# A change to a kernel

A Trainium2 kernel in raw Bass. Each change is traced through the code before it is run; then its result is given, and at the end why.

## The kernel

This version passes the check below. Parts that the changes do not touch are left out, as marked.

~~~python
from contextlib import ExitStack
import numpy as np
import concourse.bass as bass
from concourse import mybir
F32 = mybir.dt.float32
F32R = mybir.dt.float32r
I32 = mybir.dt.int32
ACT = mybir.ActivationFunctionType
ALU = mybir.AluOpType
AX_X = mybir.AxisListType.X
P = 128
N = 4096
D = 128
TILES = N // P
BLOCK = 1024
BLOCKS = N // BLOCK
BT = BLOCK // P
PAIRS = TILES // 2
BANK = 512
HALVES = BLOCK // BANK
HALF = BT // 2
UNIT = 2 * BLOCK
SLOTS = 8
HI_BUFS, LO_BUFS = 4, 4
LAYER_UNITS = BLOCKS * PAIRS
PLAIN = 4
assert PLAIN % HI_BUFS == 0 and PLAIN % LO_BUFS == 0 and PLAIN <= SLOTS
LN_EPS = 1e-5
MIN_NORM = 1e-15
BALL = float(np.float32(1.0 - 1e-5))
ATANH_CLIP = float(np.float32(1.0 - 1e-7))
ATANH_BALL = float(0.5 * (np.log1p(np.float64(np.float32(BALL))) - np.log1p(-np.float64(np.float32(BALL)))))
SERIES_BELOW = 0.2
SERIES = [1.0 / (2 * k + 1) for k in range(1, 6)]
ORDER0 = list(range(PAIRS // 2, PAIRS)) + list(range(PAIRS // 2))
ORDER1 = list(range(PAIRS))
assert SLOTS == PAIRS // 2
W0T, W0, W1_SELF, W1_AGG, EYE, CENTER, CONSTS = range(7)
def two_layers(nc, x, x_t, adj_units, consts, bias0, bias1, out):
    with ExitStack() as ctx:
        def sb(name, shape, dt=F32):
            return ctx.enter_context(nc.sbuf_tensor(name, shape, dt))
        def sem(name):
            return ctx.enter_context(nc.semaphore(name))
# ... lines 45 to 48 left out
        h_rows = sb("h_rows", [P, TILES, D])
# ... lines 50 to 56 left out
        b0_row = sb("b0_row", [P, D])
        b1_row = sb("b1_row", [P, D])
        ones = sb("ones", [P, P])
        b0_sq = sb("b0_sq", [P, 1])
        w0t_v = sb("w0t_v", [P, D + 1])
        bs = sb("bs", [P, 8])
        bn6 = sb("bn6", [P, TILES, 6])
        mv = sb("mv", [P, TILES, 2])
        S = 40
        sc = sb("sc", [P, S, TILES])
        row_sums = sb("row_sums", [P, TILES, 2])
        root_tmp = sb("root_tmp", [P, 3, TILES])
        ps_ = sb("ps_", [P, 16, BT])
        half_b = sb("half_b", [P, 2, BT])
        mhalf_b = sb("mhalf_b", [P, BT])
        psum = ctx.enter_context(nc.psum_tensor("psum", [P, 8, BANK], F32))
        turned = psum[:, 4:6, :].rearrange("p a b -> p (a b)")
# ... lines 74 to 78 left out
        made = sem("made")
        setup_v = sem("setup_v")
# ... lines 81 to 87 left out
        kept = sem("kept")
        reduced = sem("reduced")
        row_v = sem("row_v")
        row_a = sem("row_a")
# ... lines 92 to 104 left out
        last_p = sem("last_p")
        stored = sem("stored")
        ident = cst[:, EYE, :]
        def ring_pair(slot):
            return ring[:, slot, :]
        xt_sb = ring[:, 6:8, :].rearrange("p a b -> p (a b)")
        ut = [ring[:, 5, i * BLOCK:(i + 1) * BLOCK] for i in range(2)]
        ut_sq = [ring[:, 4, i * BLOCK:(i + 1) * BLOCK] for i in range(2)]
        mx_sq = [buf[:, i * HALF:(i + 1) * HALF, :] for buf in (tmp_a, tmp_b) for i in range(2)]
        MX_SQ_BUFS = len(mx_sq)
# ... lines 115 to 119 left out
        def _(sp):
            x_tiles = x.rearrange("(t p) d -> p t d", p=P)
            sp.dma_start(cst[:, :, :], consts).then_inc(const_loaded, 16)
            sp.dma_start(b0_col[:, :], bias0.rearrange("(d a) -> d a", a=1)).then_inc(const_loaded, 16)
            sp.dma_start(b0_row[:, :], bias0.rearrange("(a d) -> a d", a=1).broadcast_to([P, D])).then_inc(const_loaded, 16)
            sp.dma_start(b1_row[:, :], bias1.rearrange("(a d) -> a d", a=1).broadcast_to([P, D])).then_inc(const_loaded, 16)
            for c in range(BLOCKS):
                sp.dma_start(xt_sb[:, c * BLOCK:(c + 1) * BLOCK], x_t[:, c * BLOCK:(c + 1) * BLOCK]).then_inc(xt_loaded[c], 16)
                sp.dma_start(x_rows[:, c * BT:(c + 1) * BT, :], x_tiles[:, c * BT:(c + 1) * BT, :]).then_inc(x_loaded[c], 16)
            def load(slot, unit):
                sp.dma_start(ring_pair(slot), adj_units[unit]).then_inc(slot_loaded[slot], 16)
            for u in range(4):
                load(u, ORDER0[u])
            sp.wait_ge(projected, 2 * BLOCKS)
            for u in range(4, SLOTS):
                load(u, ORDER0[u])
            for u in range(SLOTS, PAIRS):
                if u - SLOTS < PLAIN:
                    sp.wait_ge(unit_done, u - SLOTS + 1)
                else:
                    sp.wait_ge(lo_ready, u - SLOTS + 1 - PLAIN)
                load(u % SLOTS, ORDER0[u])
            with sp.Fori(1, BLOCKS) as b:
                for u in range(PAIRS):
                    sp.wait_ge(lo_ready, b * PAIRS + (u - SLOTS + 1 - PLAIN))
                    load(u % SLOTS, b * PAIRS + ORDER0[u])
            for u in range(SLOTS, PAIRS):
                sp.wait_ge(lo_ready, LAYER_UNITS + u - SLOTS + 1 - PLAIN)
                load(u % SLOTS, (BLOCKS - 1) * PAIRS + u)
            with sp.Fori(1, BLOCKS) as b:
                for u in range(PAIRS):
                    sp.wait_ge(lo_ready, b * PAIRS + (LAYER_UNITS + u - SLOTS + 1 - PLAIN))
                    load(u % SLOTS, b * (-PAIRS) + ((BLOCKS - 1) * PAIRS + u))
        @block.gpsimd
        def _(pool):
            nc.gpsimd.memset(ones[:, :], 1.0).then_inc(made, 1)
            nc.gpsimd.memset(half_b[:, :, :], 0.5).then_inc(made, 1)
            nc.gpsimd.memset(mhalf_b[:, :], -0.5).then_inc(made, 1)
            pool.wait_ge(made, 3)
            pool.wait_ge(setup_v, 3)
            nc.gpsimd.tensor_tensor(bs[:, 1:2], bs[:, 0:1], half_b[:, 0, 0:1], ALU.pow).then_inc(setup_g, 1)
            with pool.Fori(1, BLOCKS + 1) as b:
                pool.wait_ge(post_a, (b - 1) * POST_A + POSTA["sums"])
                nc.gpsimd.tensor_tensor(ps_[:, 2:4, :], ps_[:, 0:2, :], half_b[:, :, :], ALU.pow).then_inc(post_g, 1)
                pool.wait_ge(post_v, (b - 1) * POST_V + POSTV["var"])
                nc.gpsimd.tensor_tensor(ps_[:, 12, :], ps_[:, 11, :], mhalf_b[:, :], ALU.pow).then_inc(post_g, 1)
        @block.tensor
        def _(pe):
            pe.wait_ge(const_loaded, 64)
            pe.wait_ge(made, 3)
            pe.wait_ge(setup_v, 1)
            nc.tensor.matmul(setup_ps[:, 0:1], cst[:, W0, :], b0_col[:, :], start=True, stop=True)
            nc.tensor.matmul(setup_ps[:, 1:2], ones[:, :], b0_sq[:, :], start=True, stop=True).then_inc(setup_p, 1)
            pe.wait_ge(setup_v, 3)
            def center(c):
                pe.wait_ge(xt_loaded[c], 16)
                if c >= 2:
                    pe.wait_ge(relued, c - 1)
                for h in range(HALVES):
                    q = slice(h * BANK, (h + 1) * BANK)
                    mm = nc.tensor.matmul(cen[c % 2][:, q], cst[:, CENTER, :], xt_sb[:, c * BLOCK + h * BANK:c * BLOCK + (h + 1) * BANK],
                                          start=True, stop=True)
                mm.then_inc(centered, 1)
            def project(m):
                c, first = m // 2, m % 2 * HALF
                if m == 0:
                    pe.wait_ge(setup_v, 3)
                if m % 2 == 0:
                    pe.wait_ge(relued, c + 1)
                if m >= 2:
                    pe.wait_ge(kept, 3 * (m - 2) + 2)
                for t in range(first, first + HALF):
                    nc.tensor.matmul(mx_all[:, t, 0:D + 1], ut[c % 2][:, t * P:(t + 1) * P], w0t_v[:, :], start=True, stop=True)
                if m % 2 == 0:
                    pe.wait_ge(squared, c + 1)
                for t in range(first, first + HALF):
                    mm = nc.tensor.matmul(mx_all[:, t, D + 1:D + 2], ut_sq[c % 2][:, t * P:(t + 1) * P], ones[:, 0:1], start=True, stop=True)
# ... lines 197 to 204 left out
            def multiply(n0, b, order, feat_waits, hooks, plain=0):
                acc0 = (b % 2) * HALVES
                for u, k in enumerate(order):
                    if u in hooks:
                        hooks[u]()
                    if u < plain and 2 * k in [first for first, _ in GROUPS]:
                        pe.wait_ge(tangent, [first for first, _ in GROUPS].index(2 * k) + 1)
                    if k in feat_waits:
                        pe.wait_ge(feat_hi_ready, feat_waits[k])
                        pe.wait_ge(feat_lo_ready, feat_waits[k])
                    if u < plain:
                        pe.wait_ge(slot_loaded[u], 16)
                        for e in range(2):
                            for h in range(HALVES):
                                mm = nc.tensor.matmul(psum[:, acc0 + h, :], h_rows[:, 2 * k + e, :],
                                                      ring[:, u, e * BLOCK + h * BANK:e * BLOCK + (h + 1) * BANK],
                                                      start=(u == 0 and e == 0), stop=False)
                        mm.then_inc(unit_done, 1)
                        continue
                    hb, lb = u % HI_BUFS, u % LO_BUFS
                    for part, ready, buf in (("hi", hi_ready, adj_hi[:, hb, :]), ("lo", lo_ready, adj_lo[:, lb, :])):
                        pe.wait_ge(ready, n0 + (u + 1 - PLAIN))
                        for e in range(2):
                            for w in ((feat_hi, feat_lo) if part == "hi" else (feat_hi,)):
                                for h in range(HALVES):
                                    mm = nc.tensor.matmul(psum[:, acc0 + h, :], w[:, 2 * k + e, :],
                                                          buf[:, e * BLOCK + h * BANK:e * BLOCK + (h + 1) * BANK],
                                                          start=(plain == 0 and u == 0 and part == "hi" and e == 0 and w is feat_hi),
                                                          stop=(u == PAIRS - 1 and part == "lo" and e == 1))
                    mm.then_inc(unit_done, 1)
            def turn(src, waits):
                for s, v in waits:
                    pe.wait_ge(s, v)
                for t in range(BT):
                    mm = nc.tensor.transpose(turned[:, t * P:(t + 1) * P], src[:, t, :], ident)
                mm.then_inc(turn_done, 1)
            pe.wait_ge(kept, 3 * 2 * BLOCKS - 1)
            multiply(0, 0, ORDER0, {first // 2: g + 1 for g, (first, _) in enumerate(FEATS[:-1])}, {}, plain=PLAIN)
            pe.wait_ge(feat_hi_ready, len(FEATS))
            pe.wait_ge(feat_lo_ready, len(FEATS))
            with pe.Fori(1, BLOCKS) as b:
                multiply(b * PAIRS, b, ORDER0, {}, {
                    1: lambda: turn(tmp_a, [(acc_read, b)])})
            multiply(LAYER_UNITS, 0, ORDER1, {c * BT // 2: NG + c + 1 for c in range(BLOCKS)}, {
                1: lambda: turn(tmp_a, [(acc_read, BLOCKS)])})
            def last_products(n):
                pe.wait_ge(last_a, 2 * n)
                for t in range(BT):
                    nc.tensor.matmul(prod[:, t * D:(t + 1) * D], tmp_b[:, t, :], cst[:, W1_SELF, :], start=True, stop=False)
                    mm = nc.tensor.matmul(prod[:, t * D:(t + 1) * D], tmp_a[:, t, :], cst[:, W1_AGG, :], start=False, stop=True)
                mm.then_inc(last_p, 1)
# ... lines 256 to 262 left out
        def _(act):
            def split_hi(n, u, slot, loads, first=False):
                if loads is not None:
                    act.wait_ge(slot_loaded[slot], loads * 16)
                if not first:
                    act.wait_ge(unit_done, n - HI_BUFS + 1)
                nc.scalar.activation(adj_hi[:, u % HI_BUFS, :], ring_pair(slot), ACT.Copy).then_inc(hi_ready, 1)
            act.wait_ge(setup_v, 4)
            nc.scalar.activation(bs[:, 3:4], bs[:, 2:3], ACT.Tanh).then_inc(setup_a, 1)
            for c in range(BLOCKS + 1):
                if c < BLOCKS:
# ... lines 274 to 277 left out
                if c:
                    for m in (2 * c - 2, 2 * c - 1):
                        here, tiles = slice(m % 2 * HALF, (m % 2 + 1) * HALF), slice(m * HALF, (m + 1) * HALF)
                        act.wait_ge(projected, m + 1)
                        nc.scalar.activation(h_rows[:, tiles, :], mx_all[:, here, 0:D], ACT.Copy).then_inc(kept, 1)
                        nc.scalar.activation(row_sums[:, tiles, :], mx_all[:, here, D:D + 2], ACT.Copy).then_inc(kept, 1)
                        act.wait_ge(kept, 3 * m + 1)
                        if m >= MX_SQ_BUFS:
                            act.wait_ge(reduced, m - MX_SQ_BUFS + 1)
                        nc.scalar.activation(mx_sq[m % MX_SQ_BUFS], h_rows[:, tiles, :], ACT.Square).then_inc(kept, 1)
            act.wait_ge(row_v, ROW["ln1_in"])
            nc.scalar.activation(sc[:, 9, :], sc[:, 8, :], ACT.Ln).then_inc(row_a, 1)
            act.wait_ge(row_v, ROW["tanh_in"])
            nc.scalar.activation(sc[:, 11, :], sc[:, 10, :], ACT.Tanh).then_inc(row_a, 1)
            for u in range(PLAIN, PLAIN + PRE_SPLIT):
                split_hi(u, u, u, 1, first=True)
            act.wait_ge(row_v, ROW["ln2_in"])
            nc.scalar.activation(sc[:, 13, :], sc[:, 12, :], ACT.Ln).then_inc(row_a, 1)
            def copy_acc(count_before, dst, b):
                act.wait_ge(unit_done, count_before)
                acc = psum[:, ((b - 1) % 2) * HALVES:((b - 1) % 2) * HALVES + HALVES, :] if isinstance(b, int) else \
                    psum[:, bass.ds(((b + 1) % 2) * HALVES, HALVES), :]
                return nc.scalar.activation(dst[:, :, :].rearrange("p t d -> p (t d)"), acc.rearrange("p a b -> p (a b)"), ACT.Copy)
            for u in range(PLAIN + PRE_SPLIT, PAIRS + 1):
                if u in FEAT_AT:
                    f = FEAT_AT[u]
                    rows = slice(*FEATS[f])
                    act.wait_ge(tangent, FEAT_TANGENTS[f])
                    nc.scalar.activation(feat_hi[:, rows, :], h_rows[:, rows, :], ACT.Copy).then_inc(feat_hi_ready, 1)
                if u < PAIRS:
                    split_hi(u, u, u % SLOTS, u // SLOTS + 1, first=(u < PLAIN + HI_BUFS))
            nc.scalar.activation(bs[:, 7:8], bs[:, 2:3], ACT.Tanh).then_inc(setup_a, 1)
            def post(b, step):
                base = (b - 1) * POST_A
# ... lines 312 to 319 left out
                elif step == 2:
                    nc.scalar.activation(tmp_c[:, :, :].rearrange("p t d -> p (t d)"), turned, ACT.Relu).then_inc(post_a, 1)
                elif step == 3:
                    act.wait_ge(post_a, base + 2)
# ... lines 324 to 326 left out
                elif step == 4:
                    act.wait_ge(post_v, (b - 1) * POST_V + POSTV["tanh_in"])
                    nc.scalar.activation(ps_[:, 8, :], ps_[:, 7, :], ACT.Tanh).then_inc(post_a, 1)
                elif step == 5:
                    act.wait_ge(post_v, (b - 1) * POST_V + POSTV["shift"])
# ... lines 332 to 336 left out
            POST_AT = {3: 0, 5: 1, 6: 2, 7: 3, 11: 4}
            def layer0_block(b, finish_before):
                for u in range(PAIRS):
                    if u == 1 and finish_before:
                        post(b - 1, 5)
                    if u in POST_AT:
                        post(b, POST_AT[u])
                    split_hi(b * PAIRS + u, u, u % SLOTS, b * 2 + (u // SLOTS + 1))
# ... lines 345 to 347 left out
            def feat_split(c):
                rows = slice(c * BT, (c + 1) * BT)
                act.wait_ge(post_a, (c + 1) * POST_A)
                act.wait_ge(unit_done, LAYER_UNITS - PAIRS + ORDER0.index((c + 1) * BT // 2 - 1) + 1)
                nc.scalar.activation(feat_hi[:, rows, :], h_rows[:, rows, :], ACT.Copy).then_inc(feat_hi_ready, 1)
            PRE = 2 * BLOCKS
            for u in range(PAIRS):
# ... lines 355 to 361 left out
            def last(b, step):
                if step == 0:
                    copy_acc(b * PAIRS + LAYER_UNITS, tmp_a, b).then_inc(last_a, 1)
                elif step == 1:
                    act.wait_ge(turn_done, b + BLOCKS)
                    nc.scalar.activation(tmp_b[:, :, :].rearrange("p t d -> p (t d)"), turned, ACT.Copy).then_inc(last_a, 1)
                else:
                    act.wait_ge(last_v, (b - 1) * LAST_V + LASTV["y"])
                    act.dma_start(out_blocks[b * -1 + BLOCKS], tmp_c[:, :, :]).then_inc(stored, 16)
            out_blocks = out.rearrange("(g t p) d -> g p t d", p=P, t=BT)
            LAST_AT = {3: 0, 5: 1, 11: 2}
# ... lines 373 to 381 left out
        def _(dve):
            V = nc.vector
            def steps(s, names):
                state = {"n": 0}
                def done(ins, name=None):
                    ins.then_inc(s, 1)
                    state["n"] += 1
                    if name:
                        assert names[name] == state["n"], (name, state["n"])
                    return state["n"]
                return done
            def split_lo(n, u, slot, first=False):
                dve.wait_ge(hi_ready, n + (1 - PLAIN))
                if not first:
                    dve.wait_ge(unit_done, n - LO_BUFS + 1)
                V.tensor_tensor(adj_lo[:, u % LO_BUFS, :], ring_pair(slot), adj_hi[:, u % HI_BUFS, :].bitcast(F32),
                                ALU.subtract).then_inc(lo_ready, 1)
            dve.wait_ge(const_loaded, 64)
            V.tensor_tensor(b0_sq[:, :], b0_col[:, :], b0_col[:, :], ALU.mult).then_inc(setup_v, 1)
            dve.wait_ge(setup_p, 1)
            V.tensor_copy(w0t_v[:, D:D + 1], setup_ps[:, 0:1])
            V.tensor_copy(w0t_v[:, 0:D], cst[:, W0T, :]).then_inc(setup_v, 1)
            V.tensor_copy(bs[:, 0:1], setup_ps[:, 1:2]).then_inc(setup_v, 1)
            dve.wait_ge(setup_g, 1)
            V.tensor_scalar(bs[:, 2:3], bs[:, 1:2], MIN_NORM, None, ALU.max).then_inc(setup_v, 1)
            dve.wait_ge(setup_a, 1)
            V.tensor_scalar(bs[:, 4:5], bs[:, 3:4], BALL, None, ALU.min).then_inc(setup_v, 1)
            dve.wait_ge(setup_v, 5)
            V.reciprocal(bs[:, 5:6], bs[:, 2:3]).then_inc(setup_v, 1)
            V.tensor_tensor(bs[:, 6:7], bs[:, 4:5], bs[:, 4:5], ALU.mult).then_inc(setup_v, 1)
            dve.wait_ge(setup_v, 6)
            V.tensor_tensor(bs[:, 0:1], bs[:, 4:5], bs[:, 5:6], ALU.mult).then_inc(setup_v, 1)
            cb, y2 = bs[:, 0:1], bs[:, 6:7]
            dve.wait_ge(setup_v, 8)
            done = steps(row_v, ROW)
            MB = row_sums[:, :, 0]
            def square_ut(c):
                dve.wait_ge(relued, c + 1)
                if c >= 2:
                    dve.wait_ge(projected, 2 * (c - 1))
                V.tensor_tensor(ut_sq[c % 2], ut[c % 2], ut[c % 2], ALU.mult).then_inc(squared, 1)
            def aggregate(c):
                dve.wait_ge(row_v, ROW[f"bn{c}"])
                for t in range(c * BT, (c + 1) * BT):
                    i = V.bn_aggr(mv[:, t, :], bn6[:, t, :])
                if c == BLOCKS - 1:
                    done(i, "aggr")
                    dve.wait_ge(row_v, ROW["aggr"])
                    done(V.tensor_scalar(sc[:, 0, :], mv[:, :, 1], LN_EPS, None, ALU.add), "var")
            square_ut(0)
            square_ut(1)
            for c in range(BLOCKS):
# ... lines 434 to 440 left out
                for m in (2 * c, 2 * c + 1):
                    dve.wait_ge(kept, 3 * m + 3)
                    V.tensor_reduce(sc[:, 2, m * HALF:(m + 1) * HALF], mx_sq[m % MX_SQ_BUFS], AX_X, ALU.add).then_inc(reduced, 1)
                if c + 2 < BLOCKS:
                    square_ut(c + 2)
                if c < BLOCKS - 1:
                    aggregate(c)
            dve.wait_ge(reduced, 2 * BLOCKS)
            dve.wait_ge(kept, 3 * 2 * BLOCKS)
            done(V.tensor_copy(sc[:, 1, :], row_sums[:, :, 1]), "sums")
            def r(i):
                return sc[:, i, :]
            def need(n):
                dve.wait_ge(row_v, n)
            def artanh(w, ratio, t, ln_name, ln_out, ln_count):
                done(V.tensor_scalar(r(t), r(w), -1.0, 1.0, ALU.mult, ALU.add))
                n = done(V.tensor_tensor(r(t + 3), r(w), r(w), ALU.mult))
                need(n)
                n = done(V.reciprocal(r(t + 1), r(t)))
                need(n)
                done(V.scalar_tensor_tensor(out=r(ratio), in0=r(w), scalar=1.0, in1=r(t + 1), op0=ALU.add, op1=ALU.mult), ln_name)
                n = done(V.tensor_scalar(r(t + 2), r(t + 3), SERIES[-1], None, ALU.mult))
                for co in SERIES[-2::-1]:
                    need(n)
                    n = done(V.scalar_tensor_tensor(out=r(t + 2), in0=r(t + 2), scalar=co, in1=r(t + 3), op0=ALU.add, op1=ALU.mult))
                need(n)
                done(V.tensor_scalar(r(t + 1), r(w), SERIES_BELOW, None, ALU.is_ge))
                n = done(V.scalar_tensor_tensor(out=r(t + 3), in0=r(t + 2), scalar=1.0, in1=r(w), op0=ALU.add, op1=ALU.mult))
                need(n)
                dve.wait_ge(row_a, ln_count)
                n = done(V.scalar_tensor_tensor(out=r(t), in0=r(ln_out), scalar=0.5, in1=r(t + 3), op0=ALU.mult, op1=ALU.subtract))
                need(n)
                n = done(V.tensor_tensor(r(t + 2), r(t), r(t + 1), ALU.mult))
                need(n)
                n = done(V.tensor_tensor(r(t + 4), r(t + 2), r(t + 3), ALU.add))
                need(n)
            def root(v, out_inv, out_root, shape):
                y, a = out_inv, root_tmp[:, 0:shape, :]
                i = done(V.tensor_scalar(a.bitcast(I32), v.bitcast(I32), 1, None, ALU.logical_shift_right))
                need(i)
                i = done(V.tensor_scalar(y.bitcast(I32), a.bitcast(I32), -1, 0x5F3759DF, ALU.mult, ALU.add))
                for _ in range(3):
                    need(i)
                    i = done(V.scalar_tensor_tensor(out=a, in0=y, scalar=-0.5, in1=v, op0=ALU.mult, op1=ALU.mult))
                    need(i)
                    i = done(V.tensor_tensor(a, a, y, ALU.mult))
                    need(i)
                    i = done(V.scalar_tensor_tensor(out=y, in0=a, scalar=1.5, in1=y, op0=ALU.add, op1=ALU.mult))
                need(i)
                if out_root is not None:
                    done(V.tensor_tensor(out_root[0], out_root[1], out_root[2], ALU.mult), out_root[3])
            need(ROW["sums"])
            root(sc[:, 0:3, :], sc[:, 3:6, :], (sc[:, 4:6, :], sc[:, 1:3, :], sc[:, 4:6, :], "roots"), 3)
            need(ROW["roots"])
            RSTD, UN, MN_ = r(3), r(4), r(5)
            done(V.tensor_tensor(r(15), UN, RSTD, ALU.mult))
            n = done(V.tensor_tensor(r(16), MN_, RSTD, ALU.mult))
            need(n)
            done(V.tensor_scalar(r(17), r(15), MIN_NORM, None, ALU.max))
            done(V.tensor_scalar(r(18), r(16), MIN_NORM, None, ALU.max))
            n = done(V.tensor_scalar(r(19), r(15), MIN_NORM, ATANH_CLIP, ALU.max, ALU.min))
            need(n)
            done(V.reciprocal(r(20), r(17)))
            n = done(V.reciprocal(r(21), r(18)))
            need(n)
            done(V.tensor_tensor(r(22), r(18), r(20), ALU.mult))
            artanh(19, 8, 23, "ln1_in", 9, 1)
            done(V.tensor_tensor(r(10), r(22), r(27), ALU.mult), "tanh_in")
            n = done(V.tensor_tensor(r(28), RSTD, r(21), ALU.mult))
            need(n)
            n = done(V.tensor_tensor(r(29), r(28), MB, ALU.mult))
            dve.wait_ge(row_a, 2)
            n = done(V.tensor_scalar(r(30), r(11), BALL, None, ALU.min))
            need(n)
            PN = r(30)
            done(V.tensor_tensor(r(31), PN, PN, ALU.mult))
            done(V.scalar_tensor_tensor(out=r(15), in0=r(29), scalar=cb, in1=PN, op0=ALU.mult, op1=ALU.mult))
            n = done(V.tensor_tensor(r(32), r(28), PN, ALU.mult))
            need(n)
            done(V.tensor_scalar(r(16), r(15), 2.0, 1.0, ALU.mult, ALU.add))
            n = done(V.tensor_scalar(r(17), r(31), -1.0, 1.0, ALU.mult, ALU.add))
            need(n)
            done(V.tensor_scalar(r(18), r(16), y2, None, ALU.add))
            n = done(V.scalar_tensor_tensor(out=r(20), in0=r(31), scalar=y2, in1=r(16), op0=ALU.mult, op1=ALU.add))
            need(n)
            n = done(V.tensor_scalar(r(21), r(20), MIN_NORM, None, ALU.max))
            need(n)
            n = done(V.reciprocal(r(22), r(21)))
            need(n)
            done(V.tensor_tensor(r(33), r(18), r(22), ALU.mult))
            n = done(V.tensor_tensor(r(34), r(17), r(22), ALU.mult))
            need(n)
            done(V.tensor_tensor(r(35), r(33), PN, ALU.mult))
            done(V.tensor_tensor(r(36), r(33), r(34), ALU.mult))
            done(V.tensor_scalar(r(37), r(34), y2, None, ALU.mult))
            n = done(V.tensor_scalar(r(38), r(15), 2.0, None, ALU.mult))
            need(n)
            done(V.tensor_tensor(r(16), r(35), r(35), ALU.mult))
            done(V.tensor_tensor(r(17), r(36), r(38), ALU.mult))
            n = done(V.tensor_tensor(r(18), r(37), r(34), ALU.mult))
            need(n)
            n = done(V.tensor_tensor(r(20), r(16), r(17), ALU.add))
            need(n)
            n = done(V.tensor_tensor(r(21), r(20), r(18), ALU.add))
            need(n)
            done(V.tensor_scalar(r(6), r(21), 0.0, None, ALU.max), "zn2")
            need(ROW["zn2"])
            root(sc[:, 6:7, :], sc[:, 15:16, :], (sc[:, 7, :], sc[:, 6, :], sc[:, 15, :], "zn"), 1)
            need(ROW["zn"])
            done(V.tensor_scalar(r(39), r(7), MIN_NORM, None, ALU.max))
            n = done(V.tensor_scalar(r(19), r(7), MIN_NORM, BALL, ALU.max, ALU.min))
            need(n)
            n = done(V.reciprocal(r(20), r(39)))
            artanh(19, 12, 23, "ln2_in", 13, 3)
            n = done(V.tensor_tensor(r(21), r(27), r(20), ALU.mult))
            need(n)
            done(V.tensor_tensor(r(22), r(21), r(33), ALU.mult))
            n = done(V.tensor_tensor(r(35), r(21), r(34), ALU.mult))
            need(n)
            done(V.tensor_tensor(r(36), r(22), r(32), ALU.mult))
            n = done(V.tensor_scalar(r(37), r(35), cb, None, ALU.mult))
            need(n)
            bias_part = [tmp_a, tmp_b]
            def tangent_of(g):
                rows, n = slice(*GROUPS[g]), GROUPS[g][1] - GROUPS[g][0]
                V.tensor_tensor(bias_part[g % 2][:, 0:n, :], b0_row[:, None, :].broadcast_to([P, n, D]),
                                r(37)[:, rows, None].broadcast_to([P, n, D]), ALU.mult).then_inc(row_v, 1)
                need(ROW_END + g + 1)
                for t in range(n):
                    j = GROUPS[g][0] + t
                    i = V.scalar_tensor_tensor(out=h_rows[:, j, :], in0=h_rows[:, j, :], scalar=sc[:, 36, j:j + 1],
                                               in1=bias_part[g % 2][:, t, :], op0=ALU.mult, op1=ALU.add)
                i.then_inc(tangent, 1)
            def tangent_lo(f):
                rows = slice(*FEATS[f])
                dve.wait_ge(feat_hi_ready, f + 1)
                V.tensor_tensor(feat_lo[:, rows, :], h_rows[:, rows, :], feat_hi[:, rows, :].bitcast(F32),
                                ALU.subtract).then_inc(feat_lo_ready, 1)
            ROW_END = n
            assert ROW_END == ROW["end"], ROW_END
# ... lines 581 to 592 left out
                def did(ins, count):
                    ins.then_inc(post_v, 1)
# ... lines 595 to 605 left out
                    did(V.tensor_scalar(q(7), q(10), MIN_NORM, None, ALU.max), POSTV["tanh_in"])
# ... lines 607 to 628 left out
                    did(V.tensor_scalar(q(11), mv[:, 0:BT, 1], LN_EPS, None, ALU.add), POSTV["var"])
# ... lines 630 to 633 left out
            def before_post(b, step):
                if step in (4, 5):
                    dve.wait_ge(post_v, (b - 1) * POST_V + POSTV[{4: "x", 5: "bn"}[step]])
            POST_AT = {9: 2, 11: 3, 12: 4, 13: 5, 14: 6}
# ... lines 638 to 643 left out
            def feat_split(c):
                rows = slice(c * BT, (c + 1) * BT)
                dve.wait_ge(feat_hi_ready, NG + c + 1)
                V.tensor_tensor(feat_lo[:, rows, :], h_rows[:, rows, :], feat_hi[:, rows, :].bitcast(F32),
                                ALU.subtract).then_inc(feat_lo_ready, 1)
            for u in range(PAIRS):
                split_lo(LAYER_UNITS + u, u, u % SLOTS)
# ... lines 651 to 655 left out
            def last(b, step):
                v0 = (b - 1) * LAST_V
                rows = bass.ds(b * -BT + TILES, BT) if not isinstance(b, int) else slice(TILES - b * BT, TILES - b * BT + BT)
                if step == 0:
                    V.tensor_copy(tmp_c[:, :, :], h_rows[:, rows, :]).then_inc(last_v, 1)
                else:
                    dve.wait_ge(last_p, b)
                    V.tensor_tensor(tmp_c[:, :, :], prod.rearrange("p (t d) -> p t d", d=D),
                                    b1_row[:, None, :].broadcast_to([P, BT, D]), ALU.add).then_inc(last_v, 1)
                    dve.wait_ge(last_v, v0 + 2)
                    V.scalar_tensor_tensor(out=tmp_c[:, :, :].rearrange("p t d -> p (t d)"),
                                           in0=tmp_c[:, :, :].rearrange("p t d -> p (t d)"), scalar=0.0,
                                           in1=x_rows[:, rows, :].rearrange("p t d -> p (t d)"),
                                           op0=ALU.max, op1=ALU.add).then_inc(last_v, 1)
            with dve.Fori(1, BLOCKS) as b:
                for u in range(PAIRS):
# ... lines 672 to 676 left out
                dve.wait_ge(stored, b * 16)
            last(BLOCKS, 0)
            last(BLOCKS, 1)
ROW = {"bn0": 1, "bn1": 2, "bn2": 3, "bn3": 4, "aggr": 5, "var": 6, "sums": 7, "roots": 19, "ln1_in": 31, "tanh_in": 42,
       "zn2": 66, "zn": 78, "ln2_in": 85, "end": 100}
POSTV = {"tanh_in": 6, "x": 10, "bn": 11, "var": 13, "shift": 14}
POSTA = {"sums": 3, "tanh": 4}
POST_V, POST_A = 14, 5
LASTV = {"h": 1, "y": 3}
LAST_V = 3
GROUPS = [(16, 18), (18, 24), (24, 32), (0, 8), (8, 16)]
FEATS = [(24, 32), (0, 8), (8, 16), (16, 24)]
FEAT_TANGENTS = [3, 4, 5, 2]
NG = len(FEATS)
PRE_SPLIT = 2
TANGENT_BEFORE = {4: [2], 7: [3], 9: [4]}
FEAT_LO_BEFORE = {5: [0], 8: [1], 11: [2], 13: [3]}
FEAT_AT = {8: 0, 9: 1, 11: 2, 13: 3}
KEPT_POST_ACT = {3: [0], 5: [1, 2], 6: [3], 8: [4], 11: [5]}
KEPT_FEAT_ACT = {0: [0], 3: [1], 4: [2], 11: [3]}
KEPT_POST_DVE = {7: [2], 8: [3, 4, 5], 9: [6]}
KEPT_FEAT_DVE = {0: [0], 3: [1], 4: [2], 11: [3]}
def kernel(x, adj, L0_gnn_weight, L0_gnn_bias, L1_gnn_weight, L1_gnn_bias):
    import concourse.bacc as bacc
    from concourse.bass_utils import run_bass_kernel_spmd
    x, adj, w0, w1 = (np.ascontiguousarray(a) for a in (x, adj, L0_gnn_weight, L1_gnn_weight))
# ... lines 703 to 712 left out
    args = [nc.dram_tensor(k, a.shape, mybir.dt.from_np(a.dtype), kind="ExternalInput").ap() for k, a in arrays.items()]
    args.append(nc.dram_tensor("out", (N, D), F32, kind="ExternalOutput").ap())
# ... lines 715 to 718 left out
~~~

## The check

Each version is built for the chip and then run in the instruction-level simulator with its race detector on. The run must end, and the outputs must be finite and agree with the reference within bounds. A version can fail by a data race, a semaphore race, a deadlock, NaN or inf, wrong values, a read of memory that it has not written, or a refusal by the build. The simulator fills memory that was never written with NaN and refuses most reads of bytes that still belong to an earlier tile.

## Change 1, to the kernel above

~~~diff
--- before.py
+++ after.py
@@ -30,8 +30,8 @@
 BALL = float(np.float32(1.0 - 1e-5))
 ATANH_CLIP = float(np.float32(1.0 - 1e-7))
 ATANH_BALL = float(0.5 * (np.log1p(np.float64(np.float32(BALL))) - np.log1p(-np.float64(np.float32(BALL)))))
-SERIES_BELOW = 0.2
-SERIES = [1.0 / (2 * k + 1) for k in range(1, 6)]
+SERIES_BELOW = 0.15
+SERIES = [1.0 / (2 * k + 1) for k in range(1, 4)]
 ORDER0 = list(range(PAIRS // 2, PAIRS)) + list(range(PAIRS // 2))
 ORDER1 = list(range(PAIRS))
 assert SLOTS == PAIRS // 2
@@ -59,13 +59,12 @@
         ones = sb("ones", [P, P])
         b0_sq = sb("b0_sq", [P, 1])
         w0t_v = sb("w0t_v", [P, D + 1])
-        bs = sb("bs", [P, 8])
+        bs = sb("bs", [P, 10])
         bn6 = sb("bn6", [P, TILES, 6])
         mv = sb("mv", [P, TILES, 2])
-        S = 40
-        sc = sb("sc", [P, S, TILES])
+        sc = sb("sc", [P, 40, TILES])
         row_sums = sb("row_sums", [P, TILES, 2])
-        root_tmp = sb("root_tmp", [P, 3, TILES])
+        root_tmp = sb("root_tmp", [P, 6, TILES])
         ps_ = sb("ps_", [P, 16, BT])
         half_b = sb("half_b", [P, 2, BT])
         mhalf_b = sb("mhalf_b", [P, BT])
@@ -105,6 +104,11 @@
         last_p = sem("last_p")
         stored = sem("stored")
         ident = cst[:, EYE, :]
+        rstd = sc[:, 3, :]
+        (w1, ratio1, log1, stretched, tanh_arg, tanh_out, unit, xy_p, pn, x2, xy_2, gain, A, B, den, Ax, xB, BB,
+         rden) = (sc[:, 14 + i, :] for i in range(19))
+        alpha, beta, num, over, inv = w1, log1, stretched, tanh_arg, xB
+        zn, w2_, zm, rz, ratio2, log2, shrunk = tanh_out, unit, xy_p, pn, x2, xy_2, gain
         def ring_pair(slot):
             return ring[:, slot, :]
         xt_sb = ring[:, 6:8, :].rearrange("p a b -> p (a b)")
@@ -165,8 +169,12 @@
                 nc.gpsimd.tensor_tensor(ps_[:, 12, :], ps_[:, 11, :], mhalf_b[:, :], ALU.pow).then_inc(post_g, 1)
         @block.tensor
         def _(pe):
+            def warm_up(count):
+                for _ in range(count):
+                    nc.tensor.matmul(turned[:, 0:P], ones[:, :], ones[:, :], start=True, stop=True)
+            pe.wait_ge(made, 3)
+            warm_up(8)
             pe.wait_ge(const_loaded, 64)
-            pe.wait_ge(made, 3)
             pe.wait_ge(setup_v, 1)
             nc.tensor.matmul(setup_ps[:, 0:1], cst[:, W0, :], b0_col[:, :], start=True, stop=True)
             nc.tensor.matmul(setup_ps[:, 1:2], ones[:, :], b0_sq[:, :], start=True, stop=True).then_inc(setup_p, 1)
@@ -238,6 +246,8 @@
                 for t in range(BT):
                     mm = nc.tensor.transpose(turned[:, t * P:(t + 1) * P], src[:, t, :], ident)
                 mm.then_inc(turn_done, 1)
+            pe.wait_ge(row_v, ROW["ln2_in"])
+            warm_up(8)
             pe.wait_ge(kept, 3 * 2 * BLOCKS - 1)
             multiply(0, 0, ORDER0, {first // 2: g + 1 for g, (first, _) in enumerate(FEATS[:-1])}, {}, plain=PLAIN)
             pe.wait_ge(feat_hi_ready, len(FEATS))
@@ -286,13 +296,13 @@
                             act.wait_ge(reduced, m - MX_SQ_BUFS + 1)
                         nc.scalar.activation(mx_sq[m % MX_SQ_BUFS], h_rows[:, tiles, :], ACT.Square).then_inc(kept, 1)
             act.wait_ge(row_v, ROW["ln1_in"])
-            nc.scalar.activation(sc[:, 9, :], sc[:, 8, :], ACT.Ln).then_inc(row_a, 1)
+            nc.scalar.activation(log1, ratio1, ACT.Ln).then_inc(row_a, 1)
             act.wait_ge(row_v, ROW["tanh_in"])
-            nc.scalar.activation(sc[:, 11, :], sc[:, 10, :], ACT.Tanh).then_inc(row_a, 1)
+            nc.scalar.activation(tanh_out, tanh_arg, ACT.Tanh).then_inc(row_a, 1)
             for u in range(PLAIN, PLAIN + PRE_SPLIT):
                 split_hi(u, u, u, 1, first=True)
             act.wait_ge(row_v, ROW["ln2_in"])
-            nc.scalar.activation(sc[:, 13, :], sc[:, 12, :], ACT.Ln).then_inc(row_a, 1)
+            nc.scalar.activation(log2, ratio2, ACT.Ln).then_inc(row_a, 1)
             def copy_acc(count_before, dst, b):
                 act.wait_ge(unit_done, count_before)
                 acc = psum[:, ((b - 1) % 2) * HALVES:((b - 1) % 2) * HALVES + HALVES, :] if isinstance(b, int) else \
@@ -413,8 +423,12 @@
             V.tensor_tensor(bs[:, 0:1], bs[:, 4:5], bs[:, 5:6], ALU.mult).then_inc(setup_v, 1)
             cb, y2 = bs[:, 0:1], bs[:, 6:7]
             dve.wait_ge(setup_v, 8)
+            cb_2, y2_1 = bs[:, 8:9], bs[:, 9:10]
+            V.tensor_scalar(cb_2, cb, 2.0, None, ALU.mult).then_inc(setup_v, 1)
+            V.tensor_scalar(y2_1, y2, 1.0, None, ALU.add).then_inc(setup_v, 1)
+            dve.wait_ge(setup_v, 10)
             done = steps(row_v, ROW)
-            MB = row_sums[:, :, 0]
+            dot_b = row_sums[:, :, 0]
             def square_ut(c):
                 dve.wait_ge(relued, c + 1)
                 if c >= 2:
@@ -448,127 +462,132 @@
             dve.wait_ge(reduced, 2 * BLOCKS)
             dve.wait_ge(kept, 3 * 2 * BLOCKS)
             done(V.tensor_copy(sc[:, 1, :], row_sums[:, :, 1]), "sums")
-            def r(i):
-                return sc[:, i, :]
             def need(n):
                 dve.wait_ge(row_v, n)
-            def artanh(w, ratio, t, ln_name, ln_out, ln_count):
-                done(V.tensor_scalar(r(t), r(w), -1.0, 1.0, ALU.mult, ALU.add))
-                n = done(V.tensor_tensor(r(t + 3), r(w), r(w), ALU.mult))
+            def artanh_times(w, ratio, log, logs, out, tmp, ratio_name, out_name, factor):
+                t, rt, s, w2, wk, wm, hk = (sc[:, tmp + i, :] for i in range(7))
+                i_t = done(V.tensor_scalar(t, w, -1.0, 1.0, ALU.mult, ALU.add))
+                i_w2 = done(V.tensor_tensor(w2, w, w, ALU.mult))
+                i_hk = done(V.tensor_scalar(hk, w, SERIES_BELOW, 0.5, ALU.is_ge, ALU.mult))
+                need(i_t)
+                i_rt = done(V.reciprocal(rt, t))
+                need(i_w2)
+                i_s = done(V.tensor_scalar(s, w2, SERIES[2], None, ALU.mult))
+                need(i_rt)
+                done(V.scalar_tensor_tensor(out=ratio, in0=w, scalar=1.0, in1=rt, op0=ALU.add, op1=ALU.mult), ratio_name)
+                k, i_k = factor()
+                need(i_s)
+                i_s = done(V.scalar_tensor_tensor(out=s, in0=s, scalar=SERIES[1], in1=w2, op0=ALU.add, op1=ALU.mult))
+                need(i_k)
+                i_wk = done(V.tensor_tensor(wk, w, k, ALU.mult))
+                need(i_s)
+                i_s = done(V.scalar_tensor_tensor(out=s, in0=s, scalar=SERIES[0], in1=w2, op0=ALU.add, op1=ALU.mult))
+                need(max(i_wk, i_hk))
+                i_wm = done(V.scalar_tensor_tensor(out=wm, in0=w, scalar=SERIES_BELOW, in1=wk, op0=ALU.is_lt, op1=ALU.mult))
+                i_hk = done(V.tensor_tensor(hk, hk, k, ALU.mult))
+                need(i_wm)
+                i_s = done(V.scalar_tensor_tensor(out=s, in0=s, scalar=1.0, in1=wm, op0=ALU.add, op1=ALU.mult))
+                need(i_hk)
+                dve.wait_ge(row_a, logs)
+                i_l = done(V.tensor_tensor(t, log, hk, ALU.mult))
+                need(i_l)
+                return done(V.tensor_tensor(out, t, s, ALU.add), out_name)
+            def root(v, y, a, b):
+                i = done(V.tensor_scalar(a.bitcast(I32), v.bitcast(I32), 1, None, ALU.logical_shift_right))
+                need(i)
+                i = done(V.tensor_scalar(y.bitcast(I32), a.bitcast(I32), -1, 0x5F3759DF, ALU.mult, ALU.add))
+                need(i)
+                i = done(V.tensor_tensor(a, y, v, ALU.mult))
+                need(i)
+                i = done(V.tensor_tensor(a, a, y, ALU.mult))
+                need(i)
+                i = done(V.tensor_scalar(b, a, 0.375, -1.25, ALU.mult, ALU.add))
+                need(i)
+                i = done(V.tensor_tensor(b, b, a, ALU.mult))
+                need(i)
+                i = done(V.scalar_tensor_tensor(out=y, in0=b, scalar=1.875, in1=y, op0=ALU.add, op1=ALU.mult))
+                need(i)
+                i = done(V.scalar_tensor_tensor(out=a, in0=y, scalar=-0.5, in1=v, op0=ALU.mult, op1=ALU.mult))
+                need(i)
+                i = done(V.tensor_tensor(a, a, y, ALU.mult))
+                need(i)
+                i = done(V.scalar_tensor_tensor(out=y, in0=a, scalar=1.5, in1=y, op0=ALU.add, op1=ALU.mult))
+                need(i)
+            need(ROW["sums"])
+            root(sc[:, 0:3, :], sc[:, 3:6, :], root_tmp[:, 0:3, :], root_tmp[:, 3:6, :])
+            n = done(V.tensor_tensor(sc[:, 6:8, :], sc[:, 4:6, :], sc[:, 1:3, :], ALU.mult))
+            need(n)
+            n = done(V.tensor_tensor(sc[:, 8:10, :], sc[:, 6:8, :], rstd[:, None, :].broadcast_to([P, 2, TILES]), ALU.mult))
+            need(n)
+            n = done(V.tensor_scalar(w1, sc[:, 8, :], MIN_NORM, ATANH_CLIP, ALU.max, ALU.min))
+            norms = done(V.tensor_scalar(sc[:, 10:12, :], sc[:, 8:10, :], MIN_NORM, None, ALU.max))
+            need(n)
+            def stretch():
+                need(norms)
+                n = done(V.reciprocal(sc[:, 12:14, :], sc[:, 10:12, :]))
                 need(n)
-                n = done(V.reciprocal(r(t + 1), r(t)))
-                need(n)
-                done(V.scalar_tensor_tensor(out=r(ratio), in0=r(w), scalar=1.0, in1=r(t + 1), op0=ALU.add, op1=ALU.mult), ln_name)
-                n = done(V.tensor_scalar(r(t + 2), r(t + 3), SERIES[-1], None, ALU.mult))
-                for co in SERIES[-2::-1]:
-                    need(n)
-                    n = done(V.scalar_tensor_tensor(out=r(t + 2), in0=r(t + 2), scalar=co, in1=r(t + 3), op0=ALU.add, op1=ALU.mult))
-                need(n)
-                done(V.tensor_scalar(r(t + 1), r(w), SERIES_BELOW, None, ALU.is_ge))
-                n = done(V.scalar_tensor_tensor(out=r(t + 3), in0=r(t + 2), scalar=1.0, in1=r(w), op0=ALU.add, op1=ALU.mult))
-                need(n)
-                dve.wait_ge(row_a, ln_count)
-                n = done(V.scalar_tensor_tensor(out=r(t), in0=r(ln_out), scalar=0.5, in1=r(t + 3), op0=ALU.mult, op1=ALU.subtract))
-                need(n)
-                n = done(V.tensor_tensor(r(t + 2), r(t), r(t + 1), ALU.mult))
-                need(n)
-                n = done(V.tensor_tensor(r(t + 4), r(t + 2), r(t + 3), ALU.add))
-                need(n)
-            def root(v, out_inv, out_root, shape):
-                y, a = out_inv, root_tmp[:, 0:shape, :]
-                i = done(V.tensor_scalar(a.bitcast(I32), v.bitcast(I32), 1, None, ALU.logical_shift_right))
-                need(i)
-                i = done(V.tensor_scalar(y.bitcast(I32), a.bitcast(I32), -1, 0x5F3759DF, ALU.mult, ALU.add))
-                for _ in range(3):
-                    need(i)
-                    i = done(V.scalar_tensor_tensor(out=a, in0=y, scalar=-0.5, in1=v, op0=ALU.mult, op1=ALU.mult))
-                    need(i)
-                    i = done(V.tensor_tensor(a, a, y, ALU.mult))
-                    need(i)
-                    i = done(V.scalar_tensor_tensor(out=y, in0=a, scalar=1.5, in1=y, op0=ALU.add, op1=ALU.mult))
-                need(i)
-                if out_root is not None:
-                    done(V.tensor_tensor(out_root[0], out_root[1], out_root[2], ALU.mult), out_root[3])
-            need(ROW["sums"])
-            root(sc[:, 0:3, :], sc[:, 3:6, :], (sc[:, 4:6, :], sc[:, 1:3, :], sc[:, 4:6, :], "roots"), 3)
-            need(ROW["roots"])
-            RSTD, UN, MN_ = r(3), r(4), r(5)
-            done(V.tensor_tensor(r(15), UN, RSTD, ALU.mult))
-            n = done(V.tensor_tensor(r(16), MN_, RSTD, ALU.mult))
-            need(n)
-            done(V.tensor_scalar(r(17), r(15), MIN_NORM, None, ALU.max))
-            done(V.tensor_scalar(r(18), r(16), MIN_NORM, None, ALU.max))
-            n = done(V.tensor_scalar(r(19), r(15), MIN_NORM, ATANH_CLIP, ALU.max, ALU.min))
-            need(n)
-            done(V.reciprocal(r(20), r(17)))
-            n = done(V.reciprocal(r(21), r(18)))
-            need(n)
-            done(V.tensor_tensor(r(22), r(18), r(20), ALU.mult))
-            artanh(19, 8, 23, "ln1_in", 9, 1)
-            done(V.tensor_tensor(r(10), r(22), r(27), ALU.mult), "tanh_in")
-            n = done(V.tensor_tensor(r(28), RSTD, r(21), ALU.mult))
-            need(n)
-            n = done(V.tensor_tensor(r(29), r(28), MB, ALU.mult))
+                return stretched, done(V.tensor_tensor(stretched, sc[:, 11, :], sc[:, 12, :], ALU.mult))
+            artanh_times(w1, ratio1, log1, 1, tanh_arg, 33, "ln1_in", "tanh_in", stretch)
+            n = done(V.tensor_tensor(unit, rstd, sc[:, 13, :], ALU.mult))
+            need(n)
+            done(V.scalar_tensor_tensor(out=xy_p, in0=unit, scalar=cb_2, in1=dot_b, op0=ALU.mult, op1=ALU.mult))
             dve.wait_ge(row_a, 2)
-            n = done(V.tensor_scalar(r(30), r(11), BALL, None, ALU.min))
-            need(n)
-            PN = r(30)
-            done(V.tensor_tensor(r(31), PN, PN, ALU.mult))
-            done(V.scalar_tensor_tensor(out=r(15), in0=r(29), scalar=cb, in1=PN, op0=ALU.mult, op1=ALU.mult))
-            n = done(V.tensor_tensor(r(32), r(28), PN, ALU.mult))
-            need(n)
-            done(V.tensor_scalar(r(16), r(15), 2.0, 1.0, ALU.mult, ALU.add))
-            n = done(V.tensor_scalar(r(17), r(31), -1.0, 1.0, ALU.mult, ALU.add))
-            need(n)
-            done(V.tensor_scalar(r(18), r(16), y2, None, ALU.add))
-            n = done(V.scalar_tensor_tensor(out=r(20), in0=r(31), scalar=y2, in1=r(16), op0=ALU.mult, op1=ALU.add))
-            need(n)
-            n = done(V.tensor_scalar(r(21), r(20), MIN_NORM, None, ALU.max))
-            need(n)
-            n = done(V.reciprocal(r(22), r(21)))
-            need(n)
-            done(V.tensor_tensor(r(33), r(18), r(22), ALU.mult))
-            n = done(V.tensor_tensor(r(34), r(17), r(22), ALU.mult))
-            need(n)
-            done(V.tensor_tensor(r(35), r(33), PN, ALU.mult))
-            done(V.tensor_tensor(r(36), r(33), r(34), ALU.mult))
-            done(V.tensor_scalar(r(37), r(34), y2, None, ALU.mult))
-            n = done(V.tensor_scalar(r(38), r(15), 2.0, None, ALU.mult))
-            need(n)
-            done(V.tensor_tensor(r(16), r(35), r(35), ALU.mult))
-            done(V.tensor_tensor(r(17), r(36), r(38), ALU.mult))
-            n = done(V.tensor_tensor(r(18), r(37), r(34), ALU.mult))
-            need(n)
-            n = done(V.tensor_tensor(r(20), r(16), r(17), ALU.add))
-            need(n)
-            n = done(V.tensor_tensor(r(21), r(20), r(18), ALU.add))
-            need(n)
-            done(V.tensor_scalar(r(6), r(21), 0.0, None, ALU.max), "zn2")
-            need(ROW["zn2"])
-            root(sc[:, 6:7, :], sc[:, 15:16, :], (sc[:, 7, :], sc[:, 6, :], sc[:, 15, :], "zn"), 1)
-            need(ROW["zn"])
-            done(V.tensor_scalar(r(39), r(7), MIN_NORM, None, ALU.max))
-            n = done(V.tensor_scalar(r(19), r(7), MIN_NORM, BALL, ALU.max, ALU.min))
-            need(n)
-            n = done(V.reciprocal(r(20), r(39)))
-            artanh(19, 12, 23, "ln2_in", 13, 3)
-            n = done(V.tensor_tensor(r(21), r(27), r(20), ALU.mult))
-            need(n)
-            done(V.tensor_tensor(r(22), r(21), r(33), ALU.mult))
-            n = done(V.tensor_tensor(r(35), r(21), r(34), ALU.mult))
-            need(n)
-            done(V.tensor_tensor(r(36), r(22), r(32), ALU.mult))
-            n = done(V.tensor_scalar(r(37), r(35), cb, None, ALU.mult))
+            n = done(V.tensor_scalar(pn, tanh_out, BALL, None, ALU.min))
+            need(n)
+            done(V.tensor_tensor(x2, pn, pn, ALU.mult))
+            n = done(V.tensor_tensor(xy_2, xy_p, pn, ALU.mult))
+            n_g = done(V.tensor_tensor(gain, unit, pn, ALU.mult))
+            need(n)
+            n_a = done(V.tensor_scalar(A, xy_2, y2_1, None, ALU.add))
+            n_b = done(V.tensor_scalar(B, x2, -1.0, 1.0, ALU.mult, ALU.add))
+            n_d = done(V.scalar_tensor_tensor(out=den, in0=x2, scalar=y2, in1=xy_2, op0=ALU.mult, op1=ALU.add))
+            need(n_a)
+            done(V.tensor_tensor(Ax, A, x2, ALU.mult))
+            need(n_b)
+            n = done(V.tensor_tensor(xB, xy_2, B, ALU.mult))
+            done(V.tensor_tensor(BB, B, B, ALU.mult))
+            need(n_d)
+            n_d = done(V.tensor_scalar(den, den, 1.0, MIN_NORM, ALU.add, ALU.max))
+            need(n)
+            n = done(V.tensor_tensor(Ax, Ax, xB, ALU.add))
+            need(n_d)
+            done(V.reciprocal(rden, den))
+            need(n)
+            n = done(V.tensor_tensor(Ax, Ax, A, ALU.mult))
+            done(V.tensor_tensor(alpha, A, gain, ALU.mult))
+            need(n)
+            n = done(V.scalar_tensor_tensor(out=num, in0=BB, scalar=y2, in1=Ax, op0=ALU.mult, op1=ALU.add))
+            n_e = done(V.tensor_scalar(beta, B, cb, None, ALU.mult))
+            need(n)
+            n = done(V.tensor_scalar(num, num, 0.0, None, ALU.max))
+            need(n_e)
+            done(V.tensor_tensor(alpha, alpha, rden, ALU.mult))
+            done(V.tensor_tensor(beta, beta, rden, ALU.mult))
+            need(n)
+            done(V.tensor_tensor(over, num, rden, ALU.mult))
+            root(num, inv, root_tmp[:, 0, :], root_tmp[:, 1, :])
+            n = done(V.tensor_tensor(zn, over, inv, ALU.mult))
+            need(n)
+            n = done(V.tensor_scalar(w2_, zn, MIN_NORM, BALL, ALU.max, ALU.min))
+            n_z = done(V.tensor_scalar(zm, zn, MIN_NORM, None, ALU.max))
+            need(n)
+            def shrink():
+                need(n_z)
+                return rz, done(V.reciprocal(rz, zm))
+            n = artanh_times(w2_, ratio2, log2, 3, shrunk, 33, "ln2_in", None, shrink)
+            need(n)
+            done(V.tensor_tensor(alpha, alpha, shrunk, ALU.mult))
+            n = done(V.tensor_tensor(beta, beta, shrunk, ALU.mult), "end")
             need(n)
             bias_part = [tmp_a, tmp_b]
             def tangent_of(g):
                 rows, n = slice(*GROUPS[g]), GROUPS[g][1] - GROUPS[g][0]
                 V.tensor_tensor(bias_part[g % 2][:, 0:n, :], b0_row[:, None, :].broadcast_to([P, n, D]),
-                                r(37)[:, rows, None].broadcast_to([P, n, D]), ALU.mult).then_inc(row_v, 1)
+                                beta[:, rows, None].broadcast_to([P, n, D]), ALU.mult).then_inc(row_v, 1)
                 need(ROW_END + g + 1)
                 for t in range(n):
                     j = GROUPS[g][0] + t
-                    i = V.scalar_tensor_tensor(out=h_rows[:, j, :], in0=h_rows[:, j, :], scalar=sc[:, 36, j:j + 1],
+                    i = V.scalar_tensor_tensor(out=h_rows[:, j, :], in0=h_rows[:, j, :], scalar=alpha[:, j:j + 1],
                                                in1=bias_part[g % 2][:, t, :], op0=ALU.mult, op1=ALU.add)
                 i.then_inc(tangent, 1)
             def tangent_lo(f):
@@ -677,8 +696,8 @@
                 dve.wait_ge(stored, b * 16)
             last(BLOCKS, 0)
             last(BLOCKS, 1)
-ROW = {"bn0": 1, "bn1": 2, "bn2": 3, "bn3": 4, "aggr": 5, "var": 6, "sums": 7, "roots": 19, "ln1_in": 31, "tanh_in": 42,
-       "zn2": 66, "zn": 78, "ln2_in": 85, "end": 100}
+ROW = {"bn0": 1, "bn1": 2, "bn2": 3, "bn3": 4, "aggr": 5, "var": 6, "sums": 7, "ln1_in": 27, "tanh_in": 37,
+       "ln2_in": 79, "end": 90}
 POSTV = {"tanh_in": 6, "x": 10, "bn": 11, "var": 13, "shift": 14}
 POSTA = {"sums": 3, "tanh": 4}
 POST_V, POST_A = 14, 5
~~~

### Trace

1. Hunks, in order.
 - `SERIES` drops to 3 terms and `SERIES_BELOW` to 0.15.
 - `bs` grows to 10 columns and `root_tmp` to 6 rows. `sc` keeps 40 rows.
 - Names are given to `sc` rows 14 to 32, with a second set of aliases on the same rows.
 - PE gains `warm_up(8)` twice, on `turned[:, 0:P]` (bank 4). `made` is now waited on before `const_loaded`.
 - ACT's two Ln and one Tanh use the named rows.
 - DVE adds `cb_2` and `y2_1`, with `setup_v` going to 10.
 - `artanh`, `root` and the row scalar chain are rewritten, and `ROW` is renumbered.

2. Space. `bs` grows by 8 bytes and `root_tmp` by 3*32*4 = 384. Visible sizes: `ring` 65536, `adj_hi`+`adj_lo` 65536, four row tensors of 16384 (`h_rows`, `x_rows`, `feat_hi`, `feat_lo`) 65536, three `tmp` 12288, `cst` 3072, the rest about 9.5 KB. That gives roughly 221.5 KB before and 221.8 KB after, against 229376 active bytes per partition. The old total already exceeds 208 KiB, so the 16 KiB scratch cannot be what bounds this build. About 7.5 KB of the active bytes remains, before any reserve.

3. `ROW` counts by hand. "sums" is 7. The first `root` issues 10 instructions: shift 8, magic 9, 10, 11, 12, 13, y 14, 15, 16, y 17. Next: `sc[6:8]` 18, `sc[8:10]` 19, `w1` 20, norms 21. In `artanh_times`: t 22, w2 23, hk 24, rt 25, s 26, ratio 27, equal to `"ln1_in": 27`. `stretch` gives 28, 29. Then s 30, wk 31, s 32, wm 33, hk 34, s 35, l 36, out 37, equal to `"tanh_in": 37`.

4. Counts continued: unit 38, xy_p 39, pn 40, x2 41, xy_2 42, gain 43, A 44, B 45, den 46, Ax 47, xB 48, BB 49, den 50, Ax 51, rden 52, Ax 53, alpha 54, num 55, beta 56, num 57, alpha 58, beta 59, over 60, root 61 to 70, zn 71, w2_ 72, zm 73. Second artanh: 74 to 78, ratio 79, equal to `"ln2_in": 79`; rz 80, then 81 to 88; alpha 89, beta 90, equal to `"end": 90`. Every assert holds, and `ROW_END` is 90.

5. Does each DVE read have a wait? The Trainium skill's VectorE page warns that DRAIN does not make a same-engine read-after-write safe, so each read needs a count.
 - First artanh: rt reads t after `need(22)`; s reads w2 after 23; ratio reads rt after 25; the reciprocal waits 21; stretched waits 28; s 30 waits 26; wk waits 29; s 32 waits 30; wm and `hk*k` wait max(31, 24), with k at 29; s 35 waits 33, covering s 32; l 36 waits 34 and `row_a` 1; out waits 36, covering s 35. All covered.
 - Middle: xy_p waits 38; pn waits `row_a` 2; x2, xy_2 and gain wait 40; A, B and den wait 42, covering x2 at 41; Ax 47 waits 44; xB and BB wait 45; den 50 waits 46; Ax 51 waits 48; rden waits 50; Ax 53 and alpha 54 wait 51; num 55 waits 53, covering BB 49; num 57 waits 55; alpha 58 and beta 59 wait 56, covering rden 52; over waits 57.
 - Tail: the root ends in `need(70)`; w2_ and zm wait 71; artanh starts after 72; the reciprocal waits 73; alpha 89 and beta 90 wait 88. `tangent_of` starts after 90.
 No read is bare.

6. Do the aliases overwrite live rows? Rows: w1/alpha 14, ratio1 15, log1/beta 16, stretched/num 17, tanh_arg/over 18, tanh_out/zn 19, unit/w2_ 20, xy_p/zm 21, pn/rz 22, x2/ratio2 23, xy_2/log2 24, gain/shrunk 25, xB/inv 30; artanh temporaries 33 to 39, the last legal row.
 - alpha at 54 follows the last read of w1 at 33. beta at 56 follows log1's read at 36. num at 55 follows stretched's read at 34.
 - over at 60 overwrites ACT's Tanh input; `dve.wait_ge(row_a, 2)` before pn orders that.
 - zn at 71 follows pn's read at 40. rz at 80 follows gain at 43. ratio2 at 79 follows Ax's read of x2 at 47. inv at 62 follows xB's read at 51. shrunk at 88 follows gain's read at 54.
 - ACT writes log2 over xy_2 only after `row_v` 79, beyond the read at 48.
 No live value is lost.

7. Algebra.
 - `sc[:, 8, :]` is |u|*rstd and row 9 is |mx|*rstd. Row 12 is 1/row 10 and stretched is row 11 * row 12, as old r(22). unit is rstd * row 13, old r(28).
 - xy_2 = 2*cb*unit*dot_b*pn, twice old r(15). A = xy_2 + y2 + 1, old r(18). den is old r(20), clamped.
 - num = A*(A*x2 + xy_2*B) + y2*B*B, which is old zn2 times den squared. So zn = num*rden*rsqrt(num).
 - alpha = A*gain*rden*shrunk and beta = B*cb*rden*shrunk, equal to old r(36) and r(37).

8. Accuracy. The series drops w^8/9, 2.8e-8 relative at 0.15. Above it `hk` holds 0.5*k and `wm` is zero; below it the reverse, and Ln of a finite ratio times 0 is 0. The root step 1.875 - 1.25a + 0.375a² is third order: a guess with a off by 0.07 leaves about 1e-4, and the Newton step about 1e-8. At num = 0, y is near 1e19, a is 0, y stays finite and zn is 0. No NaN arises; ATANH_CLIP and BALL keep 1-w positive.

9. New scalars. `setup_v` reaches 8 at `bs[:, 0:1]` and is waited on. `cb_2` is 9 and `y2_1` is 10, columns 8 and 9 inside the new width, followed by `dve.wait_ge(setup_v, 10)`. The other visible waits use 1, 3, 4, 5, 6, so the extra counts satisfy none early.

10. First `warm_up`. It reads `ones`, and `pe.wait_ge(made, 3)` stands before it. Another engine on bank 4? No PSUM result has been produced yet; every later PE write is on the same queue, and the skill's PSUM page says matmuls complete in program order. The definitions of `cen`, `mx_all` and `setup_ps` are left out, but whichever bank they use, their first PE write comes after. Each warm-up is `start=True, stop=True`, and no group is open.

11. Second `warm_up`. It waits `row_v` 79. DVE reached that after `dve.wait_ge(kept, 3 * 2 * BLOCKS)` = 24, so all ACT reads of `mx_all` are finished, and projection required `relued`. Could ACT or DVE be in bank 4 then? `turned` is read only after `turn_done`, from block 1; `multiply(0, ...)` writes banks 0 and 1. Deadlock? Count 79 needs `row_a` 2, which needs `row_v` 37 and projections already issued. PE's first multiply needed `tangent`, later than count 90, in any case. The wait is met.

12. Operands and names. `is_lt` then mult takes an immediate and two fp32 SBUF tensors. `rstd[:, None, :].broadcast_to` follows the form of `b0_row[:, None, :]`. `load(slot, unit)` shadows `unit` harmlessly. Removed `r`, `S` and ROW keys have no remaining printed use; the left-out parts, kernel and post, are not judged.

13. Forecast: nothing found breaks. The riskiest new access is the second warm-up's write to bank 4, closed by `pe.wait_ge(row_v, ROW["ln2_in"])` behind DVE's wait on `kept`. Next is the reuse of tanh_arg as over, closed by `dve.wait_ge(row_a, 2)`. The version is expected to pass.

Verdict before the run: it passes the check (chance of passing: 90 in 100).

### Result

The version passed the check.

## Why change 1 passed

A near version failed with a data race:

~~~text
RaceCondition: Single-core race (core 0)
READ(sc) without proper synchronization with prior op WRITE(sc) which is DVE instruction #89, but this READ is only synchronized with DVE instructions through #88.
Prior Instruction I-2430 : DVE TensorCopy wait:S[kept]>=24 out=[dt.float32@sc_set+32:[[1280, 128], [1, 32]]] in=[dt.float32@row_sums_set+1:[[64, 128], [2, 32]]]  update:S[row_v]++1
[cut]
~~~

From that version to this one:

~~~diff
--- before.py
+++ after.py
@@ -514,4 +514,5 @@
                 i = done(V.scalar_tensor_tensor(out=y, in0=a, scalar=1.5, in1=y, op0=ALU.add, op1=ALU.mult))
                 need(i)
+            need(ROW["sums"])
             root(sc[:, 0:3, :], sc[:, 3:6, :], root_tmp[:, 0:3, :], root_tmp[:, 3:6, :])
             n = done(V.tensor_tensor(sc[:, 6:8, :], sc[:, 4:6, :], sc[:, 1:3, :], ALU.mult))
@@ -578,4 +579,5 @@
             done(V.tensor_tensor(alpha, alpha, shrunk, ALU.mult))
             n = done(V.tensor_tensor(beta, beta, shrunk, ALU.mult), "end")
+            need(n)
             bias_part = [tmp_a, tmp_b]
             def tangent_of(g):
~~~

The easiest place to break is the join between the last count set before the rewritten chain and the new `root`. `done(V.tensor_copy(sc[:, 1, :], row_sums[:, :, 1]), "sums")` writes row 1 of `sc` and makes `row_v` 7. The next DVE instruction is the shift in `root`, which reads `sc[:, 0:3, :]`, row 1 included. Only `need(ROW["sums"])` stands between them. Since 7 counts every earlier `row_v` increment, that wait also covers "var" for row 0. The reduced row 2 has its own wait, `dve.wait_ge(reduced, 2 * BLOCKS)`.

The near version lacked this line. It also lacked the `need(n)` after "end", the wait that puts count 90 before `tangent_of` reads `beta`; the message does not report that second gap. Its message names the TensorCopy into `sc_set+32` as DVE #89, with a READ of `sc` ordered only through #88. The message does not print the reader; it is likely the shift.

The deciding rule is in the message, and the Trainium skill's VectorE page agrees: DRAIN does not make a same-engine read-after-write safe, and a semaphore does.

The kernel before the change had the same `need(ROW["sums"])` before its `root`. Inside the new chain each value is read behind a wait at or above its count, and the printed `ROW` values match a recount: 27, 37, 79, 90. The simulator pass shows nothing about the chip, which was not run.

The trace in hindsight. The forecast was right. Steps 3 to 6 decided it, by recounting `row_v` and checking later reads and reused rows of `sc`. Step 5 did name the second differing wait, in "`tangent_of` starts after 90". Step 5 has a gap: its list begins at the first `artanh_times` and never names the shift's read of "sums" at 7 or the line `need(ROW["sums"])`, the very place where the near version failed; "No read is bare" holds, but was not shown there. Step 2's total rests on left-out shapes of `ring`, `adj_hi` and others. Step 10 leaves `cen`, `mx_all` and `setup_ps` unplaced, and step 12 leaves kernel and post unjudged; the pass settles those for the simulator and build only.

To carry over. When a chain of Vector instructions is rewritten under renumbered counts, check its first read against the last write before the chain, as well as the reads inside: program order on the Vector engine does not cover a read-after-write without a semaphore wait or an explicit drain.
